# A change to a kernel

A Trainium2 kernel in raw Bass. Each change is traced through the code before it is run; then its result is given, and at the end why.

## The kernel

This version passes the check below. Parts that the changes do not touch are left out, as marked.

~~~python
from contextlib import ExitStack
import numpy as np
import concourse.bass as bass
from concourse import mybir
F32, BF16, I32, F32R = mybir.dt.float32, mybir.dt.bfloat16, mybir.dt.int32, mybir.dt.float32r
ALU = mybir.AluOpType
ACT = mybir.ActivationFunctionType
AX = mybir.AxisListType
P = 128
B, SEQ, D = 2, 256, 512
CTX = 512
TILES = B * SEQ // P
TPB = SEQ // P
# ... lines 14 to 18 left out
BANKS = 8
class Own:
    def __init__(self, engine, semaphore):
        self.engine, self.semaphore, self.count = engine, semaphore, 0
# ... lines 23 to 27 left out
class Core:
    def __init__(self, nc, stack):
# ... lines 30 to 36 left out
        self.ident = sb("ident", [P, P], F32)
# ... lines 38 to 45 left out
        self.bank = [stack.enter_context(nc.psum_tensor(f"bank{i}", [P, 512], F32)) for i in range(BANKS)]
# ... lines 47 to 71 left out
    def keep(self, name):
        return self.stack.enter_context(self.nc.semaphore(name))
# ... lines 74 to 76 left out
def after(step, steps=1):
# ... lines 78 to 82 left out
        self.engine, self.semaphore, self.i, self.per, self.base, self.count = engine, semaphore, i, per, base, 0
# ... lines 84 to 91 left out
        self.engine, self.semaphore, self.step, self.per, self.count = engine, semaphore, step, per, 0
# ... lines 93 to 119 left out
def norm_tensor(k, n, m, banks):
    pe = k.nc.tensor
    for t in range(TILES):
# ... lines 123 to 125 left out
        for f in range(KT):
            last = pe.transpose(banks[t % 2][:, f * P:(f + 1) * P], k.xn[:, t, f * P:(f + 1) * P], k.ident[:, :])
# ... lines 128 to 188 left out
INNER = 1376
# ... lines 190 to 192 left out
GATE, UP, DOWN = range(3)
class TernaryWeights:
# ... lines 195 to 198 left out
    def __init__(self, k, stack, dram, scratch):
# ... lines 200 to 210 left out
        names = ("scales_loaded", "zeroed", "summed", "total_psum", "totals_taken", "bounds_ready", "rounded_ready")
        self.scales_loaded, self.zeroed, self.summed, self.total_psum, self.totals_taken, self.bounds_ready, \
# ... lines 213 to 219 left out
def ternary_load(k, i, loads_before):
    tw, sp = k.ternary, k.nc.sync
# ... lines 222 to 228 left out
def ternary_sums_sync(k, first, end):
    tw, sp = k.ternary, k.nc.sync
# ... lines 231 to 234 left out
def ternary_scales_sync(k):
    tw, sp = k.ternary, k.nc.sync
# ... lines 237 to 239 left out
def ternary_sums_scalar(k, i):
    tw, a = k.ternary, k.nc.scalar
# ... lines 242 to 247 left out
def ternary_sums_vector(k, i):
    tw, v = k.ternary, k.nc.vector
# ... lines 250 to 252 left out
    v.tensor_reduce(tw.total[0:rows, i:i + 1], tw.raw[0:rows, i % 2, 0:width], AX.X, ALU.add, apply_absolute_value=True)\
     .then_inc(tw.summed, 1)
def ternary_totals_tensor(k, bank):
    tw, pe = k.ternary, k.nc.tensor
    pe.wait_ge(tw.summed, len(tw.PIECES))
    pe.matmul(bank[:, 0:len(tw.PIECES)], k.ones[:, :], tw.total[:, :], start=True, stop=True).then_inc(tw.total_psum, 1)
def ternary_bounds_vector(k, bank):
    tw, v = k.ternary, k.nc.vector
    v.wait_ge(tw.total_psum, 1)
    v.wait_ge(tw.scales_loaded, 48)
    for w in range(3):
        last = k.vown(v.tensor_reduce(tw.sums[:, w:w + 1], bank[:, tw.FIRST_OF[w]:tw.FIRST_OF[w + 1]], AX.X, ALU.add))
    k.vown.wait()
    v.engine_nop().then_inc(tw.totals_taken, 1)
# ... lines 267 to 275 left out
def ternary_round_gpsimd(k):
    tw, g = k.ternary, k.nc.gpsimd
# ... lines 278 to 290 left out
def ternary_round_sync(k):
    tw, sp = k.ternary, k.nc.sync
# ... lines 293 to 311 left out
def layer0(k, dram):
# ... lines 313 to 321 left out
    with ExitStack() as s:
# ... lines 323 to 346 left out
        bias = k.sbuf("bias", [1, D], F32, s)
# ... lines 348 to 352 left out
        S_ = {x: k.sem(f"l0_{x}") for x in names}
        WT, C, X, Y, KEYS = k.bank[0:2], k.bank[2:4], k.bank[2:4], k.bank[4:8], (k.bank[1], k.bank[0])
        weight_bank = lambda o: (k.bank[0], k.bank[2], k.bank[3], k.bank[2])[o]
        with nc.Block(no_gpsimd_drain=True) as block:
            @block.sync
            def _(sp):
# ... lines 359 to 363 left out
                sp.dma_start(bias[:, :], dram["L0_ffn_bias"].unsqueeze(0)).then_inc(S_["bias_loaded"], 16)
# ... lines 365 to 370 left out
            def _(g):
# ... lines 372 to 374 left out
                g.memset(k.ident[:, :], 0.0).then_inc(S_["identity_zeroed"], 1)
                g.memset(k.ident16[:, :], 0.0).then_inc(S_["identity_zeroed"], 1)
                g.wait_ge(S_["identity_zeroed"], 2)
                for t in (k.ident, k.ident16):
# ... lines 379 to 382 left out
                g.memset(k.ternary.total[:, :], 0.0).then_inc(k.ternary.zeroed, 1)
# ... lines 384 to 411 left out
            def _(v):
# ... lines 413 to 487 left out
                for b in range(B):
                    v.wait_ge(lw.keys_high, b + 1)
                    for j in (1, 3):
                        part = slice(j * LKV, (j + 1) * LKV)
                        own(v.tensor_tensor(lw.keysT[part, b, :], KEYS[b][part, :], lw.keysT[part, b, :], ALU.subtract))
# ... lines 493 to 500 left out
            def _(a):
                def leaves(o, first=0):
# ... lines 503 to 505 left out
                    for j in range(first, CODES // 2):
                        last = a.activation(tree[:, o % 2, j, :], bits[:, o % 2, 0, :], ACT.Identity,
                                            bias=lut[:, o, 2 * j:2 * j + 1], scale=diff[:, o, j:j + 1])
# ... lines 509 to 516 left out
                def rectified_context(b):
                    a.wait_ge(S_[f"ctx{b}_loaded"], 16)
                    for t in range(b * CPB, (b + 1) * CPB):
                        a.activation(ctx[:, t, :], ctx[:, t, :], ACT.Relu, bias=par[:, 3:4], scale=inv[:, 1:2])\
# ... lines 521 to 524 left out
                for t in range(TILES):
                    a.wait_ge(k.xn_ready, TILES * n + t + 1)
                    a.activation(k.xn[:, t, :], k.xn[:, t, :], ACT.Relu, bias=par[:, 1:2], scale=inv[:, 0:1])\
# ... lines 528 to 540 left out
                a.activation(corr[:, :], rows[:, :], ACT.Identity, bias=corr_base[:, 0:1], scale=d2s[:, 0:1]).then_inc(S_["corr_ready"], 1)
                scaled_columns(1)
                a.wait_ge(S_["corr_ready"], 1)
                for t in range(TILES):
                    a.activation(k.x[:, t, :], k.x[:, t, :], ACT.Identity, bias=corr[:, t:t + 1]).then_inc(S_["x_corrected"], 1)
# ... lines 546 to 548 left out
                for t in range(TILES):
                    a.wait_ge(k.xnT_in_psum, TILES * m + t + 1)
                    a.copy(k.xnT[:, :, t * P:(t + 1) * P],
                           X[t % 2][:, :].rearrange("p (f c) -> p f c", f=KT)).then_inc(k.xnT_ready, 1)
# ... lines 553 to 559 left out
                for b in range(B):
                    a.wait_ge(lw.keys_psum, b + 1)
                    a.copy(lw.keysT[:, b, :], KEYS[b][:, :]).then_inc(lw.keys_high, 1)
# ... lines 563 to 568 left out
            def _(pe):
                def turn_weight(o):
# ... lines 571 to 575 left out
                    for f in range(KT):
                        last = pe.transpose(weight_bank(o)[:, f * P:(f + 1) * P],
                                            tree[:, o % 2, 0, f * P:(f + 1) * P], k.ident[:, :])
# ... lines 579 to 609 left out
                def add_bias():
                    pe.wait_ge(S_["bias_loaded"], 16)
                    for t in range(TILES):
                        pe.wait_ge(S_["x_attended"], t + 1)
                        pe.matmul(Y[t][:, :], k.ones[0:1, 0:P], bias[0:1, :], start=True, stop=False, skip_group_check=True)
# ... lines 615 to 638 left out
                for t in range(TILES):
# ... lines 640 to 642 left out
                    for f in range(KT):
                        last = pe.transpose(X[t % 2][:, f * P:(f + 1) * P], k.xn[:, t, f * P:(f + 1) * P], k.ident[:, :])
# ... lines 645 to 666 left out
class LatentWeights:
    def __init__(self, k, stack):
# ... lines 669 to 675 left out
        self.keysT = sb("keysT", [P, B, CTX], F32R)
# ... lines 677 to 691 left out
def layer1_attention(k, dram):
# ... lines 693 to 696 left out
    HEADS, HD = HEADS1, D // HEADS1
    SCALE = LKV ** -0.5
    QUADS = HEADS // 4
    UNITS = TILES * HEADS
    PAIRS = B * HEADS // 2
    FIRST_PAIRS = 4
# ... lines 703 to 705 left out
    head, tile, batch = lambda u: u % HEADS, lambda u: u // HEADS, lambda u: u // (HEADS * TPB)
    with ExitStack() as s:
        wv, keysT = lw.wv, lw.keysT
        values = k.sbuf("values", [P, CTILES, D], F32, s)
        latentT = k.sbuf("latentT", [P, TILES * P], F32R, s)
        queriesT = k.sbuf("queriesT", [P, B, HEADS, SEQ], F32R, s)
        probs = k.sbuf("probs", [P, 4, CTX], F32, s)
        probsT = k.sbuf("probsT", [P, 8, CPB, P], F32, s)
        negmax = k.sbuf("negmax", [P, TILES, HEADS], F32, s)
        sums = k.sbuf("sums", [P, TILES, HEADS], F32, s)
        inverse = k.sbuf("inverse", [P, HEADS], F32, s)
        mixedT = k.sbuf("mixedT", [P, D], F32, s)
        mixed = k.sbuf("mixed", [P, D], F32, s)
        k.flags = k.xn[:, 3, :].bitcast(BF16).rearrange("p (j c) -> p j c", j=2)
        names = ("values_psum", "values_ready", "latent_psum", "latent_high",
                 "latent_low", "queries_psum", "queries_high", "queries_low", "scores_psum", "negmax_ready",
# ... lines 722 to 728 stand in the diff
        pair_bank = lambda p: O if p < FIRST_PAIRS and p % 2 == 0 else Q
        pair_out = lambda p: (p // (HEADS // 2), slice(p % (HEADS // 2) * 2, p % (HEADS // 2) * 2 + 2))
        def pairs_at(u):
            if u < 8:
# ... lines 733 to 738 stand in the diff
                ternary_sums_sync(k, TernaryWeights.SUMMED_EARLY + 2, len(TernaryWeights.PIECES))
                ternary_round_sync(k)
            @block.gpsimd
            def _(g):
                k.clear_stale()
# ... lines 744 to 746 left out
                    tile_norm_gpsimd(k, following, t)
            @block.tensor
            def _(pe):
                def queries(p):
                    if p >= FIRST_PAIRS:
# ... lines 752 to 757 stand in the diff
                            last = pe.matmul(pair_bank(p)[:, i * SEQ:(i + 1) * SEQ], lw.wqk[:, part, h * P:(h + 1) * P],
                                             latentT[:, b * SEQ:(b + 1) * SEQ], start=part == 0, stop=part == 1)
                    last.then_inc(S_["queries_psum"], 1)
                def value_rows(r):
                    if r >= CPB:
                        pe.wait_ge(S_["values_ready"], r)
                    elif r >= 2:
                        pe.wait_ge(S_["values_ready"], r - 1)
# ... lines 766 to 777 stand in the diff
                        pe.wait_ge(S_["probsT_ready"], u - 1)
                    pe.wait_ge(S_["probs_ready"], u + 1)
                    for c in range(CPB):
                        last = pe.transpose(T[u % 2][:, c * P:(c + 1) * P], probs[:, u % 4, c * P:(c + 1) * P],
                                            k.ident[:, :])
                    last.then_inc(S_["probsT_psum"], 1)
                def mix(quad, parts):
                    if 0 in parts:
                        if quad == 0:
                            pe.wait_ge(S_["queries_low"], FIRST_PAIRS - 1)
                        elif quad % QUADS == 0:
                            pe.wait_ge(S_["mixedT_ready"], quad // QUADS)
                        pe.wait_ge(S_["probsT_ready"], 4 * quad + 4)
                    for c in parts:
                        for i in range(4):
                            u = 4 * quad + i
                            h = head(u)
                            last = pe.matmul(O[i * HD:(i + 1) * HD, quad % QUADS * P:(quad % QUADS + 1) * P],
                                             values[:, batch(u) * CPB + c, h * HD:(h + 1) * HD], probsT[:, u % 8, c, :],
                                             start=c == 0, stop=c == CPB - 1)
# ... lines 798 to 810 stand in the diff
                    if t >= 2:
                        pe.wait_ge(k.xnT_ready, TILES * m + t - 1)
                    for f in range(KT):
                        last = pe.transpose(first[t % 2][:, f * P:(f + 1) * P], k.xn[:, t, f * P:(f + 1) * P], k.ident[:, :])
                    last.then_inc(k.xnT_in_psum, 1)
                value_rows(0)
# ... lines 817 to 826 left out
                for p in range(FIRST_PAIRS):
                    queries(p)
                    if p < 2:
                        value_rows(2 + p)
                pe.wait_ge(S_["latent_low"], B)
                for u in range(3):
                    if u == 2:
# ... lines 834 to 847 stand in the diff
                    if u == 10:
                        pe.wait_ge(S_["values_ready"], B * CPB)
                        ternary_totals_tensor(k, X)
                mix(UNITS // 4 - 1, range(CPB))
                turn_mixed(TILES - 1)
            @block.vector
            def _(v):
# ... lines 855 to 857 left out
                    v.tensor_copy(values[:, r, :], value_bank(r)[:, :]).then_inc(S_["values_ready"], 1)
                def queries_low(p):
                    v.wait_ge(S_["queries_high"], p + 1)
                    b, heads = pair_out(p)
                    now = queriesT[P // 2:P, b, heads, :]
                    v.tensor_tensor(now, pair_bank(p)[P // 2:P, :].rearrange("p (h q) -> p h q", h=2), now, ALU.subtract)\
# ... lines 864 to 870 stand in the diff
                    v.reciprocal(inverse[:, :], sums[:, t, :]).then_inc(S_["inverse_ready"], 1)
                    v.wait_ge(S_["inverse_ready"], t + 1)
                    v.wait_ge(S_["mixed_psum"], t + 1)
# ... lines 874 to 880 stand in the diff
                    v.tensor_tensor(k.x[:, t, :], k.x[:, t, :], mixed[:, :], ALU.add).then_inc(S_["x_updated"], 1)
                def copy_turned(u):
                    v.wait_ge(S_["probsT_psum"], u + 1)
                    v.wait_ge(S_["probsT_ready"], u)
                    if u >= 8:
                        v.wait_ge(S_["quads_done"], u // 4 - 1)
                    v.tensor_copy(probsT[:, u % 8, :, :], T[u % 2][:, :].rearrange("p (c q) -> p c q", c=CPB))\
# ... lines 888 to 897 left out
                for p in range(FIRST_PAIRS):
                    queries_low(p)
                    if p < 2:
                        value_copy(2 + p)
                for u in range(3):
# ... lines 903 to 922 stand in the diff
                    if u in (59, 60, 62):
                        tile_rows_vector(k, following, (59, 60, 62).index(u))
                    if u % 2 == 1 and u < 2 * CPB:
                        value_copy(CPB + u // 2)
                    if u in (2, 4, 6):
                        ternary_sums_vector(k, len(TernaryWeights.PIECES) - 3 + (2, 4, 6).index(u))
                    if u == 12:
                        ternary_bounds_vector(k, X)
# ... lines 931 to 946 left out
            def _(a):
                def queries_high(p):
                    a.wait_ge(S_["queries_psum"], p + 1)
                    b, heads = pair_out(p)
                    a.copy(queriesT[:, b, heads, :], pair_bank(p)[:, :].rearrange("p (h q) -> p h q", h=2))\
                     .then_inc(S_["queries_high"], 1)
                def exponentials(u):
# ... lines 954 to 960 stand in the diff
                    if u % 4 == 0 and u:
                        a.wait_ge(S_["probsT_ready"], u)
                    if u >= 8:
                        a.wait_ge(S_["quads_done"], u // 4 - 1)
                    a.copy(probsT[:, u % 8, :, :], T[u % 2][:, :].rearrange("p (c q) -> p c q", c=CPB))\
                     .then_inc(S_["probsT_ready"], 1)
                def copy_mixed(t):
# ... lines 968 to 970 left out
                    a.copy(mixedT[:, :], O[:, :]).then_inc(S_["mixedT_ready"], 1)
# ... lines 972 to 979 left out
                for p in range(FIRST_PAIRS):
# ... lines 981 to 983 left out
                for u in range(UNITS):
                    if u + 2 < UNITS:
# ... lines 986 to 988 left out
                    for p in pairs_at(u):
                        queries_high(p)
                    if u % HEADS == 2 and u > HEADS:
                        copy_mixed(tile(u) - 1)
                copy_mixed(TILES - 1)
def layer1_ffn(k, dram):
    nc, n, following = k.nc, k.tile_norms - 1, k.tile_norms
    k.tile_norms += 1
    tw = k.ternary
    I, IT, TAIL, wscale = INNER, IT1, TAIL1, tw.wscale
# ... lines 999 to 1001 left out
    with ExitStack() as s:
# ... lines 1003 to 1028 left out
        G, U, T, O = k.bank[0:2], k.bank[2:4], k.bank[4:6], k.bank[6:8]
        with nc.Block(no_gpsimd_drain=True) as block:
# ... lines 1031 to 1048 left out
            def _(a):
                def x4T_copy(t):
                    a.wait_ge(x4T_psum, t + 1)
                    a.copy(x4T[:, :, t * P:(t + 1) * P],
                           T[t % 2][:, 0:256].bitcast(BF16).rearrange("p (f c) -> p f c", f=KT)).then_inc(x4T_ready, 1)
# ... lines 1054 to 1058 left out
                def x8T_copy(t):
                    for half, (first, last) in enumerate(((0, 8), (8, IT))):
                        a.wait_ge(x8T_psum, 2 * t + half + 1)
                        rows = P if half == 0 else TAIL
                        source = T[half][:, :].bitcast(BF16).rearrange("p (f c) -> p f c", f=8)
# ... lines 1064 to 1088 left out
            def _(v):
# ... lines 1090 to 1125 left out
                def magnitude(t):
                    v.wait_ge(inner_ready, NC * (t + 1))
                    own(v.tensor_reduce(gamma[:, t:t + 1], inner[:, t % 2, :], AX.X, ALU.max, apply_absolute_value=True))
# ... lines 1129 to 1143 left out
                def update(t):
                    v.wait_ge(down_psum, t + 1)
                    v.scalar_tensor_tensor(k.x[:, t, :], O[t % 2][:, :], down_scale[:, t:t + 1], k.x[:, t, :],
# ... lines 1147 to 1176 left out
            def _(pe):
                def turn4(t):
# ... lines 1179 to 1181 left out
                    for f in range(KT):
                        last = pe.transpose(T[t % 2][:, 0:256].bitcast(BF16)[:, f * P:(f + 1) * P],
# ... lines 1184 to 1187 left out
                def turn8(t):
                    pe.wait_ge(x8_ready, t + 1)
                    for f in range(IT):
# ... lines 1191 to 1194 left out
                        last = pe.transpose(T[half][:, :].bitcast(BF16)[0:rows, f % 8 * P:(f % 8 + 1) * P],
# ... lines 1196 to 1198 left out
                def gate_up(t):
                    pe.wait_ge(x4T_ready, t + 1)
                    for c, (c0, c1) in enumerate(CHUNKS):
# ... lines 1202 to 1207 left out
                        for w, bank, ready in ((GATE, G, gate_psum), (UP, U, up_psum)):
                            for f in range(KT):
                                last = pe.matmul(bank[i % 2][:, 0:c1 - c0], x4T[:, f, t * P:(t + 1) * P],
                                                 wgu[:, w, f, c0:c1], start=f == 0, stop=f == KT - 1)
                            last.then_inc(ready, 1)
                def down(t):
# ... lines 1214 to 1217 left out
                    for f in range(IT):
# ... lines 1219 to 1221 left out
                        last = pe.matmul(O[t % 2][:, :], x8T[0:rows, f, t * P:(t + 1) * P], wd[0:rows, f, :],
# ... lines 1223 to 1264 left out
        last = g.tensor_tensor(gw.wkv[:, 1, f:f + 2], gw.raw_kv[:, f:f + 2, :], gw.wkv[:, 0, f:f + 2], ALU.subtract)
# ... lines 1266 to 1270 left out
        last = g.tensor_tensor(gw.wq[:, 1, f], gw.raw_q[:, f, :], gw.wq[:, 0, f], ALU.subtract)
    last.then_inc(gw.q_low, 1)
def layer2_attention(k, dram):
    nc, n, gw = k.nc, k.tile_norms - 1, k.group_weights
    HEADS, GROUPS, HD, REP, GW = 32, GROUPS2, HD2, REP2, GW2
    STEPS = GROUPS * B
    UNITS = REP * TPB
# ... lines 1278 to 1282 left out
    KEYS = TPB
    TURNS = (KEYS, 0, 1)
    COUNT_AT = {0: range(UNITS), 1: range(UNITS), 2: range(UNITS), STEPS - 1: range(4)}
# ... lines 1286 to 1288 left out
    with ExitStack() as s:
# ... lines 1290 to 1299 left out
        queriesT = k.sbuf("queriesT2", [P, 2, REP, SEQ], F32R, s)
        headsT = k.sbuf("headsT", [P, 2, REP, SEQ], F32R, s)
        mixed = k.sbuf("mixed2", [P, REP, SEQ], F32, s)
        keysT = k.sbuf("keysT2", [P, 2, B * CTX], F32R, s)
# ... lines 1304 to 1307 left out
        probs = k.sbuf("probs2", [P, 3, CTX], F32, s)
        probsT = k.sbuf("probsT2", [P, 2, 2, CPB, SEQ], F32R, s)
        statistics = k.stats[:, :, :].rearrange("p t s -> p (t s)")
        negmax, sums, inverse = (statistics[:, j * UNITS:(j + 1) * UNITS] for j in range(3))
# ... lines 1312 to 1317 left out
        S_ = {x: k.sem(f"l2a_{x}") for x in names}
        S, T, V, R, J = k.bank[0:2], k.bank[2:4], k.bank[4], k.bank[5], k.bank[6:8]
        wo_dram = dram["woT"].rearrange("(g h p) c -> g p h c", p=P, h=REP)
        batch = lambda step: step[1] % B
# ... lines 1322 to 1328 left out
        def turned(step, c):
            b, source = batch(step), R[:, :]
            if c == KEYS:
                return [keysT[:, part, b * CTX:(b + 1) * CTX] for part in range(2)], source
            return ([queriesT[:, part, :, c * P:(c + 1) * P] for part in range(2)],
                    source.rearrange("p (h q) -> p h q", h=REP))
        with nc.Block(no_gpsimd_drain=True) as block:
            @block.sync
            def _(sp):
                def load_o(group):
                    sp.dma_start(raw_o[:, :, :], wo_dram[group]).then_inc(S_["o_loaded"], 16)
                def spread_inverse(step):
# ... lines 1341 to 1343 left out
                    sp.dma_start(spread, k.inverse_dram.rearrange("q u -> (q u)").unsqueeze(0)
                                 .broadcast_to([P, P * UNITS])).then_inc(S_["spread_loaded"], 16)
# ... lines 1346 to 1373 left out
            def _(g):
# ... lines 1375 to 1397 left out
                def scale_heads(step, j):
# ... lines 1399 to 1403 left out
                    factors = spread.rearrange("p (q u) -> p u q", u=UNITS)[:, 2 * TPB * j:2 * TPB * (j + 1), :]
# ... lines 1405 to 1446 left out
            def _(pe):
# ... lines 1448 to 1455 left out
                def project_kv(step, j, h):
# ... lines 1457 to 1460 left out
                    elif h == 0 and not is_start(step):
                        pe.wait_ge(S_["rows_copied"], at(after(step, -1), COPIES, KV + j + 1))
                        pe.wait_ge(S_["out_added"], added(after(step, -3), j + 1))
                    r = batch(step) * CPB + 2 * j + h
# ... lines 1465 to 1469 left out
                def project_q(step, t, half):
# ... lines 1471 to 1474 left out
                    token = (batch(step) * TPB + t) * P
                    last = product((S if is_start(step) else J)[t][:, :],
# ... lines 1477 to 1480 left out
                def project_out(step, t, half, drained=None):
# ... lines 1482 to 1486 left out
                    elif half == 0:
# ... lines 1488 to 1494 left out
                def turn_rows(step, c):
# ... lines 1496 to 1499 left out
                    for h in range(REP):
                        last = pe.transpose(R[:, h * P:(h + 1) * P], rows[:, c, h * P:(h + 1) * P], k.ident[:, :])
                    last.then_inc(S_["rowsT_psum"], 1)
                def scores(step, u):
                    h, q = u // TPB, u % TPB
                    if not is_start(step) or u >= 2:
                        pe.wait_ge(S_["max_ready"], at(step, UNITS, u - 1))
                    if u < TPB:
                        pe.wait_ge(S_["rowsT_low"], at(step, CHUNKS, u + 2))
                    b = batch(step)
                    token = q * P
                    product(S[u % 2][:, :], [[queriesT[:, a, h, token:token + P] for a in range(2)]],
                            [[keysT[:, x, b * CTX:(b + 1) * CTX] for x in range(2)]]).then_inc(S_["scores_psum"], 1)
                def turn_probs(step, u):
                    if not is_start(step) or u >= 2:
                        pe.wait_ge(S_["probsT_low"], at(step, UNITS, u - 1))
                    pe.wait_ge(S_["exp_ready"], at(step, UNITS, u + 1))
                    for c in range(CPB):
                        last = pe.transpose(T[u % 2][:, c * P:(c + 1) * P], probs[:, u % 3, c * P:(c + 1) * P],
                                            k.ident[:, :])
                    last.then_inc(S_["probsT_psum"], 1)
                def mix(step, p):
                    if not is_start(step) or p >= 1:
                        pe.wait_ge(S_["mix_copied"], at(step, PAIRS, p))
                    pe.wait_ge(S_["probsT_low"], at(step, UNITS, 2 * p + 2))
                    product(V[:, 0:SEQ],
                            [[values[:, a, batch(step) * CPB + c, :] for a in range(2)] for c in range(CPB)],
# ... lines 1527 to 1554 left out
                def run(step, first=False, last=False):
                    following, before = after(step), after(step, -1)
                    for u in range(UNITS):
                        fill(step, u, first, last)
                        turn_probs(step, u)
                        if u + 2 < UNITS:
                            scores(step, u + 2)
                        elif not last:
                            scores(following, u + 2 - UNITS)
# ... lines 1564 to 1574 left out
                def turn_x(t):
# ... lines 1576 to 1578 left out
                    for f in range(KT):
                        last = pe.transpose(T[t % 2][:, f * P:(f + 1) * P], k.xn[:, t, f * P:(f + 1) * P], k.ident[:, :])
# ... lines 1581 to 1600 left out
                scores(start, 0)
                scores(start, 1)
# ... lines 1603 to 1612 left out
            def _(a):
# ... lines 1614 to 1616 left out
                def copy_kv(step, j):
# ... lines 1618 to 1627 left out
                    r = batch(step) * CPB + 2 * j
                    a.copy(values[:, 0, r:r + 2, :], both[:, :, HD:2 * HD]).then_inc(S_["values_high"], 1)
                def copy_q(step, t):
                    source = (S if is_start(step) else J)[t]
# ... lines 1632 to 1644 left out
                def exponentials(step, u):
                    a.wait_ge(S_["max_ready"], at(step, UNITS, u + 1))
                    if u >= 3:
                        a.wait_ge(S_["probsT_psum"], at(step, UNITS, u - 2))
                    elif not is_start(step):
                        a.wait_ge(S_["probsT_psum"], at(step, UNITS, min(u - 1, 0)))
                    a.activation(probs[:, u % 3, :], masked[:, u % 2, :], ACT.Exp, bias=negmax[:, u:u + 1],
                                 scale=-1.0, accum_out=sums[:, u:u + 1]).then_inc(S_["exp_ready"], 1)
                def probsT_high(step, u):
                    p = u // 2
                    a.wait_ge(S_["probsT_psum"], at(step, UNITS, u + 1))
                    if not is_start(step) or p >= 2:
                        a.wait_ge(S_["mix_psum"], at(step, PAIRS, p - 1))
                    a.copy(probsT[:, 0, p % 2, :, u % 2 * P:(u % 2 + 1) * P],
                           T[u % 2][:, :].rearrange("p (c q) -> p c q", c=CPB)).then_inc(S_["probsT_high"], 1)
# ... lines 1660 to 1676 left out
                def run(step, first=False, last=False):
                    following, before = after(step), after(step, -1)
                    odd = step[1] % 2 == 1
                    for u in range(UNITS):
# ... lines 1681 to 1693 left out
                        if u + 1 < UNITS:
                            exponentials(step, u + 1)
                        elif not last:
# ... lines 1697 to 1705 left out
                for t in range(TILES):
                    a.wait_ge(S_["xnT_psum"], t + 1)
                    a.copy(xnT2[:, 0, :, t * P:(t + 1) * P], T[t % 2][:, :].rearrange("p (f c) -> p f c", f=KT))\
# ... lines 1709 to 1724 left out
            def _(v):
                def values_low(step, j):
                    v.wait_ge(S_["values_high"], at(step, KV, j + 1))
                    r = batch(step) * CPB + 2 * j
# ... lines 1729 to 1738 left out
                def maximum(step, u):
                    v.wait_ge(S_["scores_psum"], at(step, UNITS, u + 1))
                    if not is_start(step) or u >= 2:
                        v.wait_ge(S_["exp_ready"], at(step, UNITS, u - 1))
                    v.sem_inc(S_["stepped"], 1)
                    v.tensor_tensor_reduce(masked[:, u % 2, :], S[u % 2][:, :], mask[:, u % TPB, :], -1.0, 3.4e38,
                                           ALU.add, ALU.min, negmax[:, u:u + 1]).then_inc(S_["max_ready"], 1)
                def invert(step):
                    v.wait_ge(S_["exp_ready"], at(step, UNITS, UNITS))
                    v.wait_ge(S_["heads_low"], headed(after(step, -1), 2))
                    v.reciprocal(inverse, sums).then_inc(S_["inverse_ready"], 1)
                def probsT_low(step, u):
                    p = u // 2
                    v.wait_ge(S_["probsT_high"], at(step, UNITS, u + 1))
                    columns = slice(u % 2 * P, (u % 2 + 1) * P)
                    v.tensor_tensor(probsT[:, 1, p % 2, :, columns], T[u % 2][:, :].rearrange("p (c q) -> p c q", c=CPB),
                                    probsT[:, 0, p % 2, :, columns], ALU.subtract).then_inc(S_["probsT_low"], 1)
                def add_out(step, t):
                    v.wait_ge(S_["out_psum"], at(step, TPB, t + 1))
                    tile = batch(step) * TPB + t
                    v.tensor_tensor(k.x[:, tile, :], J[t][:, :], k.x[:, tile, :], ALU.add).then_inc(S_["out_added"], 1)
                def run(step, first=False, last=False):
# ... lines 1761 to 1764 left out
                    for u in range(UNITS):
                        if u:
                            probsT_low(step, u - 1)
                        elif not first:
                            probsT_low(before, UNITS - 1)
                        if u == UNITS - 1:
# ... lines 1771 to 1773 left out
                        if u + 1 < UNITS:
                            maximum(step, u + 1)
                        elif not last:
                            maximum(following, 0)
# ... lines 1778 to 1792 left out
                for t in range(TILES):
                    v.wait_ge(S_["xnT_high"], t + 1)
                    v.tensor_tensor(xnT2[:, 1, :, t * P:(t + 1) * P], T[t % 2][:, :].rearrange("p (f c) -> p f c", f=KT),
# ... lines 1796 to 1803 left out
                maximum(start, 0)
# ... lines 1805 to 1810 left out
                probsT_low(final, UNITS - 1)
# ... lines 1812 to 1891 left out
def tail(k, dram):
# ... lines 1893 to 1896 left out
    LORAS, RANK = 8, 16
# ... lines 1898 to 1900 left out
    with ExitStack() as s:
# ... lines 1902 to 1936 left out
        bias = sb("bias3", [P, D])
# ... lines 1938 to 1941 left out
        probs = sb("probs3", [P, TILES, LORAS])
# ... lines 1943 to 1954 left out
        S_ = {x: k.sem(f"tail_{x}") for x in names}
        k.plain_ready = S_["plain_ready"]
        T = k.bank[0:2]
        turned_from = lambda t: T[t % 2][:, :].rearrange("p (f c) -> p f c", f=KT)
        with nc.Block(no_gpsimd_drain=True) as block:
            @block.sync
            def _(sp):
# ... lines 1962 to 1971 left out
                sp.dma_start(bias[:, :], dram["L3_ffn_bias"].unsqueeze(0).broadcast_to([P, D])).then_inc(S_["lora_loaded"], 16)
# ... lines 1973 to 1995 left out
            def _(pe):
                def keep_busy(bank, count):
                    for _ in range(count):
                        pe.matmul(k.bank[bank][:, :], k.ident16[:, :],
                                  k.ident16[:, :].unsqueeze(1).broadcast_to([P, KT, P]), start=True, stop=True)
                def turn(n, t):
# ... lines 2002 to 2006 left out
                    for f in range(KT):
                        last = pe.transpose(T[t % 2][:, f * P:(f + 1) * P], k.xn[:, t, f * P:(f + 1) * P], k.ident[:, :])
                    last.then_inc(S_["turned_psum"], 1)
                def expert_logits(t):
# ... lines 2011 to 2013 left out
                    for f in range(KT):
                        last = pe.matmul(k.bank[2][:, t * EXPERTS:(t + 1) * EXPERTS], k.xnT[:, f, t * P:(t + 1) * P],
# ... lines 2016 to 2025 left out
                for t in range(TILES):
                    last = pe.transpose(k.bank[3][0:EXPERTS, t * P:(t + 1) * P], dense[:, t, :], k.ident[:, :])
                last.then_inc(S_["denseT_psum"], 1)
                pe.wait_ge(S_["denseT_ready"], 1)
                for t in range(TILES):
                    pe.matmul(k.bank[4 + t][:, :], denseT[:, t * P:(t + 1) * P], ebias[:, :],
# ... lines 2032 to 2039 left out
                for j, (blk, c) in enumerate((blk, c) for blk in (1, 0, 2) for c in range(2)):
                    first, end = max(0, 1 - blk), min(KT, KT + 1 - blk)
                    last = pe.matmul(k.bank[2][:, first * 4:end * 4], band[:, c, blk, :],
# ... lines 2043 to 2045 left out
                for source, ready, bank, done in ((z, "z_ready", 3, "sum_psum"), (sq, "sq_ready", 0, "sumsq_psum")):
                    pe.wait_ge(S_[ready], 1)
                    pe.matmul(k.bank[bank][:, 0:16], k.ones[:, :], source[:, :, :, :].rearrange("p f r b -> p (f r b)"),
                              start=True, stop=True).then_inc(S_[done], 1)
                keep_busy(7, 20)
                for t in range(TILES):
                    pe.wait_ge(S_["gated_ready"], KT * (t // TPB + 1))
                    for f in range(KT):
                        last = pe.transpose(k.bank[4 + t][:, f * P:(f + 1) * P],
                                            gated[:, 1, f, t // TPB, t % TPB * P:(t % TPB + 1) * P], k.ident[:, :])
                    last.then_inc(S_["back_psum"], 1)
                def low_rank(t):
                    for f in range(KT):
                        last = pe.matmul(k.bank[2 + t // 2][:, t % 2 * 256:t % 2 * 256 + LORAS + LOW],
                                         k.xnT[:, f, t * P:(t + 1) * P], wra[:, f, :], start=f == 0, stop=f == KT - 1)
                    last.then_inc(S_["low_psum"], 1)
                def dense_product(t):
                    for f in range(KT):
                        for i, (a, b) in enumerate(PARTS):
                            pe.matmul(k.bank[4 + t][:, :], xnT2[:, a, f, t * P:(t + 1) * P], wb[:, b, f, :],
# ... lines 2066 to 2080 left out
                for t in range(TILES):
                    pe.wait_ge(S_["low_ready"], t + 1)
                    last = pe.transpose(k.bank[0][:, t * P:(t + 1) * P], low[:, t, :], k.ident[:, :])
                last.then_inc(S_["lowT_psum"], 1)
                pe.wait_ge(S_["lowT_ready"], 1)
                for t in range(TILES):
                    pe.matmul(k.bank[4 + t][:, :], lowT[:, t * P:(t + 1) * P], bm[:, :],
                              start=False, stop=True, skip_group_check=True).then_inc(S_["out_psum"], 1)
            @block.vector
            def _(v):
# ... lines 2091 to 2098 left out
                own(v.tensor_tensor(logits[:, :, :], k.bank[2][:, 0:TILES * EXPERTS].rearrange("p (t e) -> p t e", e=EXPERTS),
                                    rbias[:, :].unsqueeze(1).broadcast_to([P, TILES, EXPERTS]), ALU.add))
                own.wait()
                own(v.tensor_reduce(top[:, :], logits[:, :, :], AX.X, ALU.max))
# ... lines 2103 to 2112 left out
                own(v.tensor_reduce(total[:, :], expd[:, :, :], AX.X, ALU.add))
                own(v.tensor_reduce(wsum[:, :], best[:, :, :], AX.X, ALU.add))
# ... lines 2115 to 2123 left out
                def mixed(t):
                    v.wait_ge(S_["mix_psum"], t + 1)
                    v.scalar_tensor_tensor(k.x[:, t, :], k.bank[4 + t][:, :], total[:, t:t + 1], k.x[:, t, :],
# ... lines 2127 to 2132 left out
                for b in range(B):
# ... lines 2134 to 2138 left out
                    own(v.tensor_reduce(features[:, 0, :, 0, b], parts[:, 0, :, b], AX.X, ALU.max))
# ... lines 2140 to 2149 left out
                v.tensor_copy(z[:, :, :, :].rearrange("p f r b -> p (f r b)"), k.bank[2][:, 0:16]).then_inc(S_["z_ready"], 1)
# ... lines 2151 to 2182 left out
                def gated_back(t):
                    v.wait_ge(S_["back_psum"], t + 1)
                    v.tensor_tensor(k.x[:, t, :], k.bank[4 + t][:, :], k.x[:, t, :], ALU.add).then_inc(S_["x_gated"], 1)
# ... lines 2186 to 2237 left out
                for t in range(TILES):
                    v.wait_ge(S_["out_psum"], t + 1)
                    v.tensor_tensor(k.x[:, t, :], k.bank[4 + t][:, :], k.x[:, t, :], ALU.add).then_inc(S_["x_done"], 1)
            @block.scalar
            def _(a):
# ... lines 2243 to 2255 left out
                a.activation(expd[:, :, :], logits[:, :, :], ACT.Exp).then_inc(S_["expd_ready"], 1)
                a.wait_ge(S_["denseT_psum"], 1)
                a.copy(denseT[:, :], k.bank[3][0:EXPERTS, :]).then_inc(S_["denseT_ready"], 1)
# ... lines 2259 to 2269 left out
                a.activation(sq[:, :, :, :], z[:, :, :, :], ACT.Exp, scale=-1.0).then_inc(S_["exp_ready"], 1)
# ... lines 2271 to 2278 left out
                a.activation(gexp[:, :, :], gates[:, :, :], ACT.Exp).then_inc(S_["gexp_ready"], 1)
                a.wait_ge(S_["lowT_psum"], 1)
                a.copy(lowT[:, :], k.bank[0][:, :]).then_inc(S_["lowT_ready"], 1)
def build(nc, dram, out):
    ternary = [nc.dram_tensor(f"ternary{w}", (INNER, D) if w == DOWN else (D, INNER), BF16, kind="Internal").ap()
               for w in range(3)]
    inverse = nc.dram_tensor("inverse_sums", (P, 8), F32, kind="Internal").ap()
# ... lines 2286 to 2304 left out
def layout(inputs):
# ... lines 2306 to 2323 left out
    G, H = 8, 128
# ... lines 2325 to 2357 left out
~~~

## The check

Each version is built for the chip and then run in the instruction-level simulator with its race detector on. The run must end, and the outputs must be finite and agree with the reference within bounds. A version can fail by a data race, a semaphore race, a deadlock, NaN or inf, wrong values, a read of memory that it has not written, or a refusal by the build. The simulator fills memory that was never written with NaN and refuses most reads of bytes that still belong to an earlier tile. The race detector takes semaphore waits and drains, with what follows from them, as order. Queue order serves between TensorE's matmuls and transposes, except in the row-tile case below; on another engine it does not order a compute instruction's write after an earlier compute instruction's read, whatever the distance. It also counts as data races, when nothing orders them, two engines on one PSUM bank and 32-partition quadrant, reads included; two matmuls from different row tiles of one tiling mode into one bank and quadrant; and two Pool instructions in which different Q7 cores both read or both write the same 16 partitions, the cores being counted from each operand's start partition. A wait on an engine's compute instruction covers its earlier compute instructions. Most reads of SBUF or PSUM bytes last written under another tensor's name are refused, padding included.

## Change 1, to the kernel above

~~~diff
--- before.py
+++ after.py
@@ -722,7 +722,9 @@
                  "probs_ready", "probsT_psum", "probsT_ready", "quads_done", "mixedT_ready", "mixed_psum", "inverse_ready",
                  "mixed_ready", "x_updated")
         S_ = {x: k.sem(f"l1a_{x}") for x in names}
-        S, T, O, Q, X = k.bank[0:3], k.bank[3:5], k.bank[5], k.bank[6], k.bank[7]
+        T, O, Q, X = k.bank[3:5], k.bank[5], k.bank[6], k.bank[7]
+        THREE, TURN_MIXED = 16, 6
+        score_bank = lambda u: k.bank[u % 3] if u < THREE else (X, k.bank[1], k.bank[2], k.bank[0])[(u - THREE) % 4]
         first = k.bank[0:2]
         value_bank = lambda r: k.bank[2] if r in (0, 2) else X
         latent_bank = lambda b: (Q, T[0])[b]
@@ -733,6 +735,13 @@
                 return (FIRST_PAIRS + u // 2,) if u % 2 == 0 else ()
             p = HEADS // 2 + (u - 8) // 4
             return (p,) if u % 4 == 0 and p < PAIRS else ()
+        def scores_at(u):
+            if u + 3 < THREE:
+                return (u + 3,)
+            return tuple(x for x in ((u + 3, u + 4) if u + 3 == THREE else (u + 4,)) if x < UNITS)
+        def pairs_by(u):
+            return FIRST_PAIRS + sum(len(pairs_at(x)) for x in range(min(u, UNITS)))
+        FIRST_AFTER_MIX = {pairs_by(HEADS * (t + 1) + TURN_MIXED): t + 1 for t in range(TILES - 1)}
         with nc.Block(no_gpsimd_drain=True) as block:
             @block.sync
             def _(sp):
@@ -752,6 +761,8 @@
                         pe.wait_ge(S_["queries_low"], p)
                     elif p >= 2:
                         pe.wait_ge(S_["queries_low"], p - 1)
+                    if p in FIRST_AFTER_MIX:
+                        pe.wait_ge(S_["mixed_ready"], FIRST_AFTER_MIX[p])
                     b, heads = pair_out(p)
                     for i, h in enumerate(range(heads.start, heads.stop)):
                         for part in range(2):
@@ -766,12 +777,16 @@
                     pe.matmul(value_bank(r)[:, :], keysT[:, r // CPB, (r % CPB) * P:(r % CPB + 1) * P], wv[:, :],
                               start=True, stop=True).then_inc(S_["values_psum"], 1)
                 def scores(u):
-                    if u >= 3:
+                    if u == THREE:
+                        pe.wait_ge(k.ternary.totals_taken, 1)
+                    elif u > THREE:
+                        pe.wait_ge(S_["probs_ready"], u - 3)
+                    elif u >= 3:
                         pe.wait_ge(S_["probs_ready"], u - 2)
                     if u % 2 == 0 and tile(u) % TPB == 0:
                         pe.wait_ge(S_["queries_low"], batch(u) * HEADS // 2 + head(u) // 2 + 1)
                     q = tile(u) % TPB
-                    pe.matmul(S[u % 3][:, :], queriesT[:, batch(u), head(u), q * P:(q + 1) * P], keysT[:, batch(u), :],
+                    pe.matmul(score_bank(u)[:, :], queriesT[:, batch(u), head(u), q * P:(q + 1) * P], keysT[:, batch(u), :],
                               start=True, stop=True).then_inc(S_["scores_psum"], 1)
                 def turn(u):
                     if u >= 2:
@@ -798,13 +813,10 @@
                     if CPB - 1 in parts:
                         last.then_inc(S_["quads_done"], 1)
                 def turn_mixed(t):
-                    if t >= 1:
-                        pe.wait_ge(S_["mixed_ready"], t)
-                    else:
-                        pe.wait_ge(k.ternary.totals_taken, 1)
+                    pe.wait_ge(S_["queries_low"], pairs_by(HEADS * (t + 1) + TURN_MIXED))
                     pe.wait_ge(S_["mixedT_ready"], t + 1)
                     for g in range(QUADS):
-                        last = pe.transpose(X[:, g * P:(g + 1) * P], mixedT[:, g * P:(g + 1) * P], k.ident[:, :])
+                        last = pe.transpose(Q[:, g * P:(g + 1) * P], mixedT[:, g * P:(g + 1) * P], k.ident[:, :])
                     last.then_inc(S_["mixed_psum"], 1)
                 for t in range(TILES):
                     pe.wait_ge(k.tile_xn, TILES * n + t + 1)
@@ -834,14 +846,14 @@
                         pe.wait_ge(S_["values_ready"], CPB - 1)
                     scores(u)
                 for u in range(UNITS):
-                    if u + 3 < UNITS:
-                        scores(u + 3)
+                    for x in scores_at(u):
+                        scores(x)
                     turn(u)
                     for p in pairs_at(u):
                         queries(p)
                     if u % 4 in MIXED_AT and u >= 4:
                         mix(u // 4 - 1, MIXED_AT[u % 4])
-                    if u % HEADS == 4 and u > HEADS:
+                    if u % HEADS == TURN_MIXED and u > HEADS:
                         turn_mixed(tile(u) - 1)
                     if u % 2 == 1 and u < 2 * CPB:
                         value_rows(CPB + u // 2)
@@ -864,7 +876,7 @@
                      .then_inc(S_["queries_low"], 1)
                 def maximum(u):
                     v.wait_ge(S_["scores_psum"], u + 1)
-                    v.tensor_reduce(negmax[:, tile(u), head(u):head(u) + 1], S[u % 3][:, :], AX.X, ALU.max, negate=True)\
+                    v.tensor_reduce(negmax[:, tile(u), head(u):head(u) + 1], score_bank(u)[:, :], AX.X, ALU.max, negate=True)\
                      .then_inc(S_["negmax_ready"], 1)
                 def add_mixed(t):
                     v.wait_ge(S_["probs_ready"], HEADS * (t + 1))
@@ -874,7 +886,7 @@
                     if t >= 1:
                         v.wait_ge(S_["x_updated"], t)
                     v.tensor_tensor(mixed[:, :].rearrange("p (h d) -> p h d", h=HEADS),
-                                    X[:, :].rearrange("p (h d) -> p h d", h=HEADS),
+                                    Q[:, :].rearrange("p (h d) -> p h d", h=HEADS),
                                     inverse[:, :].unsqueeze(2).broadcast_to([P, HEADS, HD]), ALU.mult)\
                      .then_inc(S_["mixed_ready"], 1)
                     v.wait_ge(S_["mixed_ready"], t + 1)
@@ -903,20 +915,20 @@
                     maximum(u)
                 counts = 0
                 for u in range(UNITS):
-                    if u + 3 < UNITS:
-                        maximum(u + 3)
+                    for x in scores_at(u):
+                        maximum(x)
                     for p in pairs_at(u - 1) if u else ():
                         queries_low(p)
                     if u % 4 == 3:
                         copy_turned(u)
-                    if u % HEADS == 5 and u > HEADS:
+                    if u % HEADS == TURN_MIXED + 1 and u > HEADS:
                         add_mixed(tile(u) - 1)
                         v.wait_ge(S_["x_updated"], tile(u))
                         own(v.bn_stats(k.stats[:, tile(u) - 1, :], k.x[:, tile(u) - 1, :]))
-                    if u % HEADS == 7 and u > HEADS:
+                    if u % HEADS == TURN_MIXED + 3 and u > HEADS:
                         own.wait()
                         own(v.bn_aggr(k.meanvar[:, tile(u) - 1, :], k.stats[:, tile(u) - 1, :]))
-                    if u % HEADS == 8 and u > HEADS:
+                    if u % HEADS == TURN_MIXED + 4 and u > HEADS:
                         own.wait()
                         v.tensor_scalar(k.varep[:, tile(u) - 1:tile(u)], k.meanvar[:, tile(u) - 1, 1:2], EPS, None, ALU.add)\
                          .then_inc(k.tile_variance, 1)
@@ -954,7 +966,7 @@
                     a.wait_ge(S_["negmax_ready"], u + 1)
                     if u >= 4:
                         a.wait_ge(S_["probsT_psum"], u - 3)
-                    a.activation(probs[:, u % 4, :], S[u % 3][:, :], ACT.Exp, bias=negmax[:, tile(u), head(u):head(u) + 1],
+                    a.activation(probs[:, u % 4, :], score_bank(u)[:, :], ACT.Exp, bias=negmax[:, tile(u), head(u):head(u) + 1],
                                  accum_out=sums[:, tile(u), head(u):head(u) + 1]).then_inc(S_["probs_ready"], 1)
                 def copy_turned(u):
                     a.wait_ge(S_["probsT_psum"], u + 1)
~~~

### Trace

**Step 1. The hunks in order.**
- Names: `S` is removed. `score_bank(u)` uses banks 0–2 in rotation up to `THREE = 16`, then `X` (bank 7), 1, 2, 0. `TURN_MIXED = 6`.
- `scores_at`, `pairs_by` and `FIRST_AFTER_MIX` are added.
- `queries`: a new wait on `mixed_ready`.
- `scores`: new waits (`totals_taken`, `probs_ready`) and a new bank.
- `turn_mixed`: goes from `X` to `Q` (bank 6). Its `mixed_ready` and `totals_taken` waits go and a `queries_low` wait comes.
- Tensor loop: scores run four ahead after the change-over; `turn_mixed` moves from u%16 = 4 to 6.
- Vector: `maximum` reads `score_bank`; `add_mixed` reads `Q`; `add_mixed`, `bn_stats`, `bn_aggr` and `varep` move.
- Scalar: `exponentials` reads `score_bank`.

**Step 2. Constants.** `HEADS1` is not printed. The tests `u in (59, 60, 62)` and `u < 8` fit HEADS = 16, so UNITS = 64, PAIRS = 16 and CPB = 4.
`pairs_at` gives pairs 4, 5, 6, 7 at u = 0, 2, 4, 6, then 8, 9, … 15 at u = 8, 12, … 36.
`pairs_by(22)` = 4+4+4 = 12, `pairs_by(38)` = 16, and `pairs_by(54)` and `pairs_by(70)` = 16.
So `FIRST_AFTER_MIX` is {12: 1, 16: 3}. The key 16 first holds 2 and is overwritten by 3, and no pair 16 exists. Only `queries(12)` gets the wait.

**Step 3. Is each unit scored once, in order?** The preamble does 0–2. For u = 0..12 the unit is u+3 (3..15). u = 13 gives (16, 17). u = 14 gives 18, and u = 59 gives 63. From u = 60 the filter leaves nothing. Tensor and vector loops use the same function, so `scores_psum` and `negmax_ready` counts still equal unit + 1.

**Step 4. Score banks: is the old content read before it is overwritten?**
- Unit 15: bank 0, waits `probs_ready` 13, so unit 12 is done.
- Unit 16: bank 7, waits only `totals_taken`.
- Unit 17: bank 1, waits 14, which covers unit 13 (13%3 = 1).
- Unit 18: bank 2, waits 15, which covers unit 14.
- Unit 19: bank 0, waits 16, which covers unit 15.
- Unit 20: bank 7, waits 17, which covers unit 16.
- Unit 63: index 47%4 = 3, bank 0, waits 60, which covers unit 59 in the same bank.

Each exponential waits `negmax_ready` at u+1, so the vector read of that bank is finished before the scalar read starts and before `probs_ready` rises. Neither a write-after-read nor a two-reader bank conflict remains here.

**Step 5. Bank 7 at unit 16.** Its earlier users are value rows and the totals matmul. At u = 10 the tensor queue waits `values_ready` at `B * CPB` = 8 before the totals matmul, so all value copies are over. The vector engine reads totals in `ternary_bounds_vector`, does `k.vown.wait()`, then `engine_nop().then_inc(tw.totals_taken, 1)`. The wait stands before the increment, so `totals_taken` ≥ 1 means the reads are finished. That is the order unit 16 needs.

**Step 6. Can u = 13 deadlock?** `scores(16)` needs bounds, at vector trip 12. Before it the vector engine needs `maximum(15)` (tensor trip 12) and `copy_turned(11)` (tensor trip 11). The totals matmul is at trip 10, and the piece sums are at vector trips 2, 4 and 6. All are earlier than tensor trip 13. `scores(17)` needs exp(13), issued by scalar trip 11, with `maximum(13)` at vector trip 10. Satisfiable.
In the steady state, `scores(u+4)` waits `probs_ready` u+1, which `turn(u)` in the same trip asks for anyway.
Query needs: `scores(32)` at trip 28 needs `queries_low` 9, pair 8 from trip 8; `scores(40)` at trip 36 needs 13, pair 12 from trip 24; `scores(46)` at trip 42 needs 16, pair 15 from trip 36. None needs a later trip.

**Step 7. Bank 6 shared by queries and turned heads.** `turn_mixed(0)` at trip 22 waits `queries_low` 12. Pairs 0..11 have then been read by scalar (`queries_high`) and by vector, which waits on scalar. The last, pair 11, is issued at tensor trip 20 and subtracted at vector trip 21.
Pair 12 at trip 24 waits `mixed_ready` 1. `add_mixed(0)` runs at vector trip 23; it needs `mixed_psum` 1 from trip 22, and before it `maximum(27)` and `copy_turned(23)`, both from tensor trip 23. No cycle.
`turn_mixed(1)` at trip 38 waits `queries_low` 16. Pair 15's subtract is at vector trip 37. The read by `add_mixed(0)` precedes pair 12 on the tensor queue.

**Step 8. The removed `mixed_ready` wait.** Does anything order `turn_mixed(2)` after the vector read in `add_mixed(1)`? `queries_low` 16 does not: it was met at vector trip 37, and `add_mixed(1)` is at trip 39.
Follow the scores instead. `add_mixed(1)` stands after `maximum(43)` and before `maximum(44)` on the vector queue, and it waits on `mixed_ready` for its own product. exp(44) waits `negmax_ready` 45. The tensor queue at trip 54 runs `scores(58)`, which waits `probs_ready` 55, so exp(44) and exp(54) are done. A wait on an engine's compute instruction covers its earlier compute instructions, so the read is ordered before the transpose.
For `turn_mixed(3)`: `add_mixed(2)` is at vector trip 55, before `maximum(60)`. The final `mix(15, …)` waits `probsT_ready` 64, and the copies behind it follow `turn(60)`, which waits `probs_ready` 61. Ordered too, through a chain rather than a named wait.

**Step 9. `mixedT` and `O`.** `copy_mixed(1)` comes at scalar trip 34, after `turn_mixed(0)` read `mixedT` at tensor trip 22. Its wait lines are left out. Whether they name `mixed_psum` or a later `quads_done`, both come after trip 22 in the tensor queue; this is not proved from print. `mix(4, …)` still waits `mixedT_ready` 1 before writing `O`.

**Step 10. Moved statistics.** `bn_stats` at 23, 39, 55; `own.wait()` then `bn_aggr` at 25, 41, 57; `own.wait()` then `varep` at 26, 42, 58. `tile_rows_vector` starts at 59, after the third `varep`. The margin shrinks to one trip, but the order holds and each dependent vector step still has its wait.

**Step 11. Legality.** Every score is 512 fp32 columns, one bank, as the Trainium skill's PSUM page requires. The transposes into `Q` span all 128 rows, as do the query matmuls, so no row-tile mix arises. `add_mixed` keeps one PSUM input. Unseen lines that still named `S` would fail, but none is printed.

**Step 12. Weighing.** No fault was found. The riskiest new access is `transpose(Q…)` in `turn_mixed(2)`, against `add_mixed(1)`; it is closed by `pe.wait_ge(S_["probs_ready"], u - 3)` in `scores`, through `negmax_ready`. Next is unit 16 in bank 7, closed by `totals_taken`. What remains uncertain lies in the left-out waits of `copy_mixed`. The forecast is a pass.

Verdict before the run: it passes the check (chance of passing: 90 in 100).

### Result

The version passed the check. It also gave the right result on a Trainium2 chip.

## Why change 1 passed

A near version failed with a data race:

~~~text
PsumBankConflict: PSUM bank conflict (core 0): Activation READ(bank6) and the earlier PE WRITE(bank6) both use PSUM bank 6, partitions 0-31, and nothing orders them: the earlier instruction is PE instruction #410 and engine Activation is only synchronized with PE instructions through #406.
Prior Instruction I-1191 :  PE Matmult out=[dt.float32@bank6_set+384:[[512, 128], [1, 128]]] in=[dt.float32@ident_set:[[128, 128], [1, 128]], dt.float32@layer1_attention_mixedT_set+384:[[512, 128], [1, 128]]] start_tensor_calc=True stop_tensor_calc=True is_transpose=True tile_size=(128, 128) tile_position=(0, 0)  update:S[l1a_mixed_psum]++1
[cut]
~~~

From that version to this one (the hunks that bear on the fault; 2 others are left out):

~~~diff
--- before.py
+++ after.py
@@ -724,5 +724,5 @@
         S_ = {x: k.sem(f"l1a_{x}") for x in names}
         T, O, Q, X = k.bank[3:5], k.bank[5], k.bank[6], k.bank[7]
-        THREE = 16
+        THREE, TURN_MIXED = 16, 6
         score_bank = lambda u: k.bank[u % 3] if u < THREE else (X, k.bank[1], k.bank[2], k.bank[0])[(u - THREE) % 4]
         first = k.bank[0:2]
@@ -814,5 +814,5 @@
                         last.then_inc(S_["quads_done"], 1)
                 def turn_mixed(t):
-                    pe.wait_ge(S_["queries_low"], pairs_by(HEADS * (t + 1) + 4))
+                    pe.wait_ge(S_["queries_low"], pairs_by(HEADS * (t + 1) + TURN_MIXED))
                     pe.wait_ge(S_["mixedT_ready"], t + 1)
                     for g in range(QUADS):
@@ -854,5 +854,5 @@
                     if u % 4 in MIXED_AT and u >= 4:
                         mix(u // 4 - 1, MIXED_AT[u % 4])
-                    if u % HEADS == 4 and u > HEADS:
+                    if u % HEADS == TURN_MIXED and u > HEADS:
                         turn_mixed(tile(u) - 1)
                     if u % 2 == 1 and u < 2 * CPB:
~~~

Bank 6 serves both query pairs and turned heads, so the easiest break is a transpose overwriting a pair that has not yet been read.

In the near version `turn_mixed(0)` stood at tensor trip 20, after `queries(11)` of the same trip. It waited for `queries_low` `pairs_by(20)` = 11, which covers only pairs 0 to 10. Nothing held the transposes for the reads of pair 11.

The message fits. Activation reads bank 6, unordered with PE #410, a transpose of `mixedT`, and is synchronized only through #406. That is likely `queries_high(11)`, with #406 the last matmul of pair 11. Trip 36 had the same gap: the wait was 15 while pair 15 had just been issued.

Here `TURN_MIXED` = 6 puts the turns at trips 22 and 38, and `pe.wait_ge(S_["queries_low"], pairs_by(HEADS * (t + 1) + TURN_MIXED))` asks for 12 and 16. Every issued pair is then read, since the vector subtract waits `queries_high`. Both edits count: a wait for 12 at trip 20 would block, because vector trip 21 first needs `maximum(25)`, scored at tensor trip 21 (not run).

The deciding rule is the PSUM page's: two engines must be kept apart by bank and quadrant. The message applies it.

The trace in hindsight. The forecast was right. Step 7 decided it: `queries_low` 12 at trip 22 covers pair 11, and `mixed_ready` 1 holds pair 12.

Step 9 is false where it says of `copy_mixed(1)`: "this is not proved from print". Scalar trip 32 runs `queries_high(14)`, which waits `queries_psum` 15, raised at tensor trip 32, after the transposes of trip 22; `copy_mixed(1)` is at scalar trip 34.

Step 12 ranked another access as riskiest; the near run broke at step 7's. Step 6's scalar trip 11 for exp(13) rests on left-out lines. The pass settles any unseen use of `S` and, for the simulator's race detector, the hidden `copy_mixed` waits; the chip run gave the right result.

To carry over. When a PSUM bank gains a second kind of tile and a semaphore count guards the switch, compare that count with everything the tensor queue has already issued into the bank by that trip, including the same trip's earlier calls.
